# A change to a kernel

A Trainium2 kernel in raw Bass. Each change is traced through the code before it is run; then its result is given, and at the end why.

## The inputs

From the reference program:

~~~python
kernel_name = 'mk_xattn_ffn_d2_seqx_r4_ea1f86'
~~~

The reference program's inputs, by name, type and shape:

~~~text
x: float32 [16, 256, 512]
ctx_2048: float32 [16, 256, 512]
L0_xattn_theta_w: float32 [128, 256]
L0_xattn_theta_b: float32 [128]
L0_xattn_phi_w: float32 [128, 256]
L0_xattn_phi_b: float32 [128]
L0_xattn_g_w: float32 [128, 256]
L0_xattn_g_b: float32 [128]
L0_xattn_ln_gamma: float32 [128, 512]
L0_xattn_ln_beta: float32 [128, 512]
L0_xattn_out_w: float32 [256, 128]
L0_xattn_out_b: float32 [256]
L0_ffn_W_base: float32 [512, 512]
L0_ffn_b_base: float32 [512]
L0_ffn_W_router: float32 [8, 512]
L0_ffn_A_w: float32 [8, 8, 512]
L0_ffn_B_w: float32 [8, 512, 8]
L1_xattn_gamma: float32 []
L1_ffn_router_weight: float32 [512, 64]
L1_ffn_gate_proj: float32 [64, 512, 192]
L1_ffn_up_proj: float32 [64, 512, 192]
L1_ffn_down_proj: float32 [64, 192, 512]
~~~

## The kernel

This version passes the check below. Parts that the changes do not touch are left out, as marked.

~~~python
from contextlib import ExitStack
import numpy as np
import concourse.bass as bass
from concourse import mybir
ALU = mybir.AluOpType
ACT = mybir.ActivationFunctionType
X = mybir.AxisListType.X
F32 = mybir.dt.float32
F32R = mybir.dt.float32r
I32 = mybir.dt.int32
U32 = mybir.dt.uint32
P = 128
EPS = 1e-5
class Step:
    def __init__(self, line, run):
        self.line, self.run, self.waited, self.count = line, run, False, None
class Line:
    def __init__(self, sem):
        self.sem, self.items = sem, []
    def wait(self, *steps):
        for s in steps:
            if s is not None:
                s.waited = True
                self.items.append(("wait", s))
    def do(self, run, *after):
        self.wait(*after)
        self.last = Step(self, run)
        self.items.append(("do", self.last))
        return self.last
    def dma(self, run, done, *after):
        self.wait(*after)
        mark = done.next()
        self.items.append(("dma", (run, done.sem)))
        return mark
    def number(self):
        n = 0
        for kind, s in self.items:
            if kind == "do" and s.waited:
                n += 1
                s.count = n
    def play(self, engine):
        reached = {}
        for kind, s in self.items:
            if kind == "wait":
                sem, count = (s.line.sem, s.count) if isinstance(s, Step) else (s.sem, s.count)
                if reached.get(id(sem), 0) < count:
# ... lines 47 to 54 left out
class Mark:
    def __init__(self, sem, count):
        self.sem, self.count, self.waited = sem, count, True
class Arrivals:
    def __init__(self, sem):
        self.sem, self.count = sem, 0
    def next(self):
        self.count += 16
        return Mark(self.sem, self.count)
class Bank:
    def __init__(self, ap):
        self.ap, self.free = ap, []
class Ring:
    def __init__(self, banks):
        self.banks, self.n = banks, 0
    def take(self):
        self.n += 1
        return self.banks[(self.n - 1) % len(self.banks)]
def build(nc, a, out, slots_dram, dims):
    B, HALF, T, L, NHEAD, DQ, NE, NEXP, CAP, TOPK, NRANK = (
        dims[k] for k in ("B", "HALF", "T", "L", "NHEAD", "DQ", "NE", "NEXP", "CAP", "TOPK", "NRANK"))
    C = T // P
    NR = NE * NRANK
    NF = NR + 1
    ROWS = B * HALF * P
    INNER = dims["INNER"]
    IC = INNER // 2
    ROW = T + 1 + NEXP
    NSLOT = NEXP * CAP
    SCALE = float(DQ) ** -0.5
    SK = 3 * DQ
    SKM = SK + 2
    HPH = NHEAD // HALF
    stack = ExitStack()
    with stack:
        def sem(name):
            return stack.enter_context(nc.semaphore(name))
        def sb(name, shape, dt=F32, on=stack):
            return on.enter_context(nc.sbuf_tensor(name, shape, dt))
        PE, DVE, ACTE, POOL, SP = (Line(sem(n)) for n in ("pe_done", "dve_done", "act_done", "pool_done", "sp_done"))
        def arrivals(name):
            return Arrivals(sem(name))
        psum = [stack.enter_context(nc.psum_tensor(f"bank{i}", [P, 512], F32)) for i in range(8)]
        banks = [Bank(t) for t in psum]
        def mm(bank_ap, lhsT, rhs, start, stop, *after):
            return PE.do(lambda e: e.matmul(bank_ap, lhsT, rhs, start=start, stop=stop), *after)
        def tr(bank_ap, src, ident_ap, *after):
            return PE.do(lambda e: e.transpose(bank_ap, src, ident_ap), *after)
        small = ExitStack()
        stack.enter_context(small)
        ident = sb("ident", [P, P])
        ones = sb("ones", [P, P])
        def A(name, shape, dt=F32):
            return sb(name, shape, dt, small)
# ... lines 109 to 126 left out
        gamma1 = A("gamma1", [P, 1])
        rows = [A(f"row{i}", [P, HALF, ROW]) for i in range(2)]
        fill_row = rows[0]
        weights_in = arrivals("weights_in")
        def load(dst, src):
            return SP.dma(lambda e: e.dma_start(dst, src), weights_in)
        NX = 4
# ... lines 134 to 139 left out
        def load_batch(b):
            xb, cb = x_buf[b % NX], ctx_buf[b % 2]
            mx = SP.dma(lambda e: e.dma_start(xb[:, :, :], a["x"][b].rearrange("(h p) t -> p h t", p=P)),
                        x_in[b % NX], *x_free[b % NX])
            mc = SP.dma(lambda e: e.dma_start(cb[:, :, :], a["ctx"][b].rearrange("(h p) t -> p h t", p=P)),
                        ctx_in[b % 2], *ctx_free[b % 2])
            loaded[b] = (mx, mc)
# ... lines 147 to 159 left out
        load(route_w[:, :, :], a["route_w"].rearrange("(c p) o -> p c o", p=P))
        weights_ready = load(gamma1[:, :], a["gamma1"])
        q_st = [A(f"q_stack{i}", [SKM, NHEAD, T], F32R) for i in range(2)]
        k_st = [A(f"k_stack{i}", [SKM, NHEAD, T], F32R) for i in range(2)]
        v_t = [A(f"v_t{i}", [P, C, NHEAD, 2 * DQ]) for i in range(2)]
        max_col = [A(f"max_col{i}", [P, C, SKM]) for i in range(2)]
        m0 = POOL.do(lambda e: e.memset(ident[:, :], 0.0))
        ident_ok = POOL.do(lambda e: e.affine_select(out=ident[:, :], in_=ident[:, :], compare_op=ALU.not_equal,
                                                     fill=1.0, base=0, pattern=[[-1, P]], channel_multiplier=1), m0)
        ones_ok = POOL.do(lambda e: e.memset(ones[:, :], 1.0))
        mw_ok = POOL.do(lambda e: e.memset(mean_w[:, :], 1.0 / P))
        below_ok = POOL.do(lambda e: e.affine_select(out=below[:, :], in_=ones[:, :], compare_op=ALU.is_gt, fill=0.0,
                                                     base=0, pattern=[[1, P]], channel_multiplier=-1), ones_ok)
# ... lines 173 to 178 left out
        for c in range(2):
            dst = fill_row[:, c, T:T + 1].bitcast(I32)
            fill_ok = POOL.do(lambda e, d=dst, c=c: e.iota(d, pattern=[[0, 1]], base=ROWS + c * P,
                                                           channel_multiplier=1), f0)
        rn = POOL.do(lambda e: e.iota(row_no[:, :], pattern=[[P, 2]], base=0, channel_multiplier=1,
                                      allow_small_or_imprecise_dtypes=True))
        for i in range(2):
            POOL.do(lambda e, t=max_col[i]: e.memset(t[:, :, :], 0.0))
            consts_ok2 = POOL.do(lambda e, t=v_t[i]: e.memset(t[:, :, :, :], 1.0))
            consts_ok = DVE.do(lambda e, t=k_st[i]: e.memset(t[SK:SKM, :, :].bitcast(F32), 1.0))
        slots_filled = arrivals("slots_filled")
        EG = NEXP // 4
        for g in range(4):
            dst = slots_dram[g * EG * CAP:(g + 1) * EG * CAP, :].rearrange("(e c p) w -> p e c w", c=2, p=P)
            for e_ in range(EG):
                d = slots_dram[(g * EG + e_) * CAP:(g * EG + e_ + 1) * CAP, :].rearrange("(c p) w -> p c w", p=P)
                fm = SP.dma(lambda e, d=d: e.dma_start(d, fill_row[:, :, :]), slots_filled, fill_ok, f0)
        spare = out[ROWS:ROWS + CAP, :].rearrange("(c p) t -> p c t", p=P)
# ... lines 197 to 200 left out
        g_sb = A("g_sb", [P, T])
        prob = A("prob", [P, C, T])
        prob_t = A("prob_t", [P, C, T])
        lat = A("lat", [P, T])
        x_t = A("x_t", [P, HALF, C, P])
        x_t4 = A("x_t4", [P, HALF, C, P])
        hi = A("hi", [P, HALF, T], F32R)
        lo = A("lo", [P, HALF, T], F32R)
        row_stat = A("row_stat", [P, HALF, 6])
        row_mv = A("row_mv", [P, HALF, 2])
        row_rstd = A("row_rstd", [P, HALF])
# ... lines 212 to 226 left out
        gate = A("gate", [P, HALF, 2, NE])
        gated = A("gated", [P, HALF, NF])
        gated_t = A("gated_t", [NF, HALF, P])
        p_t = [A(f"p_t{i}", [P, T]) for i in range(4)]
        q_max = [A(f"q_max{i}", [P, C]) for i in range(2)]
        pair_sb = [A(f"pair_sb{i}", [P, T]) for i in range(2)]
        sum_inv = A("sum_inv", [P, C, 2])
        att_q = [A(f"att_q{i}", [P, C, 2, 2 * DQ]) for i in range(2)]
        r_max = A("r_max", [P, HALF])
        r_sum = A("r_sum", [P, HALF])
# ... lines 237 to 244 left out
        over = A("over", [P, HALF, NEXP])
        grid = A("grid", [P, HALF, NEXP])
        slot8 = A("slot8", [P, HALF, TOPK])
        slot_i = [A(f"slot_i{i}", [P, HALF, TOPK], I32) for i in range(2)]
        gated_one = DVE.do(lambda e: e.memset(gated[:, :, :], 1.0))
        seen_ok = DVE.do(lambda e: e.memset(seen[:, :], 0.0))
        for line in (PE, ACTE, DVE, POOL):
            line.wait(weights_ready, consts_ok, consts_ok2, ident_ok, below_ok, mw_ok, rn, gated_one, seen_ok)
        s_ring, st_ring, pv_ring = Ring(banks[0:2]), Ring(banks[2:4]), Ring(banks[4:5])
        prep_ring, side_ring = Ring(banks[5:7]), Ring(banks[7:8])
        last = {}
        g = last.get
        def norm_stats(src, st, m, r, ready):
            for i in range(HALF):
                s = DVE.do(lambda e, i=i: e.bn_stats(st[:, i, :], src[i]), *ready)
                agg = DVE.do(lambda e, i=i: e.bn_aggr(m[:, i, :], st[:, i, :]), s)
            v = POOL.do(lambda e: e.tensor_scalar(r[:, :], m[:, :, 1], EPS, None, ALU.add), agg)
            return POOL.do(lambda e: e.tensor_tensor(r[:, :], r[:, :], neg_half[:, :], ALU.pow), v)
        def norm_apply(src, dst, m, r, *after):
            for i in range(HALF):
                o = DVE.do(lambda e, i=i: e.tensor_scalar(dst[i], src[i], m[:, i, 0:1], r[:, i:i + 1],
                                                          ALU.subtract, ALU.mult), *after)
            return o
        def halves(t):
            return [t[:, i, 0:T] for i in range(HALF)]
        heads_done = []
        ready3 = {}
        k_in = [arrivals(f"k_in{i}") for i in range(2)]
        q_in = [arrivals(f"q_in{i}") for i in range(2)]
        def prepare(b):
            xb, cb = x_buf[b % NX], ctx_buf[b % 2]
            x_ok, c_ok = loaded[b]
            def split_hi(src, src_ok):
                return ACTE.do(lambda e: e.copy(hi[:, :, :], src), src_ok, g("stacked"))
            def stack_rows(dst, part, places, done, *after):
                for n in places:
                    for hq in range(HPH):
                        last["stacked"] = SP.dma(lambda e, n=n, hq=hq: e.dma_start(
                            dst[n * DQ:(n + 1) * DQ, hq:NHEAD:HPH, :].bitcast(F32),
                            part[hq * DQ:(hq + 1) * DQ, :, :].bitcast(F32)),
                            done, g(("s_mm", b - 2)), g(("st_mm", b - 2)), *after)
                return last["stacked"]
            def split_lo(src, h_ok):
                return DVE.do(lambda e: e.tensor_tensor(lo[:, :, :], src, hi[:, :, :].bitcast(F32), ALU.subtract),
                              h_ok, stacked)
            w = norm_stats(halves(xb), row_stat, row_mv, row_rstd, [x_ok])
            yield
            yield
            xn_ok = norm_apply(halves(xb), halves(xn), row_mv, row_rstd, w, g("xn_read"))
            yield
            def project(wt, src, dst, col, rdy):
                bk = prep_ring.take()
                for k in range(HALF):
                    m = mm(bk.ap[:, :], wt[:, k, :], src[:, k, :], k == 0, k == HALF - 1, rdy, *bk.free)
                s = ACTE.do(lambda e: e.activation(dst[:, :], bk.ap[:, :], ACT.Identity, bias=lat_b[:, col:col + 1]),
                            m, g("scores_mm"))
                bk.free = [s]
                return s
# ... lines 303 to 315 left out
            for c in range(C):
                bk = prep_ring.take()
                m = mm(bk.ap[:, :], theta[:, c * P:(c + 1) * P], phi[:, :], True, True, th_ok, phi_ok, *bk.free)
                r = DVE.do(lambda e, bk=bk, c=c: e.tensor_reduce(neg_max[:, c:c + 1], bk.ap[:, :], X, ALU.max), m,
                           g("latent_exp"))
                r = DVE.do(lambda e, c=c: e.tensor_scalar(neg_max[:, c:c + 1], neg_max[:, c:c + 1], -1.0, None,
                                                          ALU.mult), r)
                s = ACTE.do(lambda e, bk=bk, c=c: e.activation(prob[:, c, :], bk.ap[:, :], ACT.Exp,
                                                              bias=neg_max[:, c:c + 1], accum_out=exp_sum[:, c:c + 1]),
                            r, g("prob_tr"), g("exp_sum_read"))
                bk.free = [s]
                if c % 2 or c == 0:
                    yield
            last["scores_mm"], last["latent_exp"] = m, s
            r = DVE.do(lambda e: e.reciprocal(exp_sum[:, :], exp_sum[:, :]), s)
            norm = [DVE.do(lambda e, c=c: e.tensor_scalar(prob[:, c, :], prob[:, c, :], exp_sum[:, c:c + 1],
                                                          None, ALU.mult), r) for c in range(C)]
            last["exp_sum_read"] = norm[-1]
            yield
            for j in range(C):
                bk = prep_ring.take()
                for c in range(C):
                    m = tr(bk.ap[:, c * P:(c + 1) * P], prob[:, c, j * P:(j + 1) * P], ident[:, :], norm[c], *bk.free)
                s = ACTE.do(lambda e, bk=bk, j=j: e.copy(prob_t[:, j, :], bk.ap[:, :]), m, g("lat_mm"))
                bk.free = [s]
                if j % 2:
                    yield
            last["prob_tr"] = m
            bk = prep_ring.take()
            for j in range(C):
                m = mm(bk.ap[:, :], g_sb[:, j * P:(j + 1) * P], prob_t[:, j, :], j == 0, j == C - 1, s, g_ok, *bk.free)
# ... lines 347 to 359 left out
            for j2 in range(C // 2):
                bk = prep_ring.take()
                for j in range(2):
                    for k in range(HALF):
                        m = tr(bk.ap[:, (j * HALF + k) * P:(j * HALF + k + 1) * P],
                               cb[:, k, (2 * j2 + j) * P:(2 * j2 + j + 1) * P], ident[:, :], c_ok, *bk.free)
                for j in range(2):
                    s = ACTE.do(lambda e, bk=bk, j=j, j2=j2: e.activation(
                        v_t[b % 2][:, 2 * j2 + j, :, 0:DQ],
                        bk.ap[:, j * HALF * P:(j + 1) * HALF * P].rearrange("p (h d) -> p h d", d=DQ),
                        ACT.Copy, scale=gamma1[:, 0:1]), m, g(("pv_mm", b - 2)))
                bk.free = [s]
            vt_ok, ctx_tr = s, m
            stacked = g("stacked")
            h_ok = split_hi(cb[:, :, :], c_ok)
            stack_rows(k_st[b % 2], hi, (0, 1), k_in[b % 2], h_ok)
            yield
            k_read = split_lo(cb[:, :, :], h_ok)
            ks_ok = stack_rows(k_st[b % 2], lo, (2,), k_in[b % 2], k_read)
            yield
            bk = prep_ring.take()
# ... lines 381 to 412 left out
            for k in range(HALF):
                bk = prep_ring.take()
                for c in range(C):
                    m = tr(bk.ap[:, c * P:(c + 1) * P], xn[:, k, c * P:(c + 1) * P], ident[:, :], xn_ok, *bk.free)
                t_ok = ACTE.do(lambda e, bk=bk, k=k: e.copy(x_t[:, k, :, :],
                                                           bk.ap[:, :].rearrange("p (c q) -> p c q", c=C)),
                               m, g("ffn_mm"))
                bk.free = [t_ok]
            xn_read = m
            yield
            bk = prep_ring.take()
            W1 = NE + NR
            for k in range(HALF):
# ... lines 426 to 481 left out
            h_ok = split_hi(xn[:, :, :], xn_ok)
            stack_rows(q_st[b % 2], hi, (0, 2), q_in[b % 2], h_ok)
            yield
            last["xn_read"] = q_read = split_lo(xn[:, :, :], h_ok)
            qs_ok = stack_rows(q_st[b % 2], lo, (1,), q_in[b % 2], q_read)
            ready3[b] = (qs_ok, ks_ok, vt_ok, x2)
            yield
        pt_free = [None] * 4
        attended, rows_ok, col_ok = {}, {}, {}
        tails = []
        def score_chunk(H, c):
            b, h = divmod(H, NHEAD)
            qs_ok, ks_ok, _, _ = ready3[b]
            bk = s_ring.take()
            m = mm(bk.ap[:, :], q_st[b % 2][0:SK, h, c * P:(c + 1) * P], k_st[b % 2][0:SK, h, :], True, True,
                   qs_ok, ks_ok, *bk.free)
            last[("s_mm", b)] = m
            r = DVE.do(lambda e: e.tensor_reduce(q_max[H % 2][:, c:c + 1], bk.ap[:, :], X, ALU.max), m)
            bk.free = [r]
            if c == C - 1:
                mc = max_col[H % 2]
                m1 = DVE.do(lambda e: e.tensor_scalar(mc[:, :, SK].bitcast(F32R), q_max[H % 2][:, :], -1.0, None,
                                                      ALU.mult), r, g(("mc_tr", H % 2)))
                col_ok[H] = DVE.do(lambda e: e.scalar_tensor_tensor(out=mc[:, :, SK + 1], in0=q_max[H % 2][:, :],
                                                                    scalar=-1.0, in1=mc[:, :, SK], op0=ALU.mult,
                                                                    op1=ALU.subtract), m1)
        def max_rows(H):
            b, h = divmod(H, NHEAD)
            mc = max_col[H % 2]
            bk = side_ring.take()
            for c in range(C):
                m = tr(bk.ap[0:SKM, c * P:(c + 1) * P], mc[:, c, :], ident[:, :], col_ok[H], *bk.free)
            last[("mc_tr", H % 2)] = m
            s = ACTE.do(lambda e: e.copy(q_st[b % 2][SK:SKM, h, :], bk.ap[SK:SKM, :]), m, g(("st_mm", b - 2)))
            bk.free = [s]
            rows_ok[H] = s
        pv_bank = {}
        def key_chunk(H, j):
            b, h = divmod(H, NHEAD)
            bk = st_ring.take()
            m = mm(bk.ap[:, :], k_st[b % 2][0:SKM, h, j * P:(j + 1) * P], q_st[b % 2][0:SKM, h, :], True, True,
                   rows_ok[H], *bk.free)
            last[("st_mm", b)] = m
            slot = (H * C + j) % 4
            s = ACTE.do(lambda e: e.activation(p_t[slot][:, :], bk.ap[:, :], ACT.Exp, scale=SCALE), m, pt_free[slot])
            bk.free = [s]
            return H, j, slot, s
        def weighted(H, j, slot, s):
            b, h = divmod(H, NHEAD)
            if j == 0 and h % 2 == 0:
                pv_bank[H // 2] = pv_ring.take()
            pv = pv_bank[H // 2]
            base = 2 * DQ * (h % 2)
            m = mm(pv.ap[base:base + 2 * DQ, :], v_t[b % 2][:, j, h, :], p_t[slot][:, :], j == 0, j == C - 1, s,
                   ready3[b][2], *(pv.free if j == 0 and h % 2 == 0 else []))
            pt_free[slot] = m
            last[("pv_mm", b)] = m
            if j == C - 1:
                heads_done.append(H)
            if j == C - 1 and h % 2 == 1:
                pair = H // 2
                cp = ACTE.do(lambda e: e.copy(pair_sb[pair % 2][:, :], pv.ap[:, :]), m, g(("pair_tr", pair - 2)))
                pv.free = [cp]
                tails.append(finish_pair(pair, cp))
        def finish_pair(pair, cp):
            b, h = divmod(2 * pair, NHEAD)
            half, n = h // HPH, pair % 2
            bk = side_ring.take()
            for c in range(C):
                m = tr(bk.ap[:, c * P:(c + 1) * P], pair_sb[n][:, c * P:(c + 1) * P], ident[:, :], cp, *bk.free)
            last[("pair_tr", pair)] = m
            turned = bk.ap[:, :].rearrange("p (c i s d) -> p c i s d", c=C, i=2, s=2)
            r = DVE.do(lambda e: e.reciprocal(sum_inv[:, :, :], turned[:, :, :, 1, 0]), m)
            for c in range(C):
                o = DVE.do(lambda e, c=c: e.tensor_tensor(
                    att_q[half][:, c, n, :].rearrange("p (i d) -> p i d", i=2), turned[:, c, :, 0, :],
                    sum_inv[:, c, :].unsqueeze(2).to_broadcast([P, 2, DQ]), ALU.mult), r, g(("att_tr", half)))
            bk.free = [o]
            yield
            if n == 1:
                bk = side_ring.take()
                for c in range(C):
                    m = tr(bk.ap[:, c * P:(c + 1) * P], att_q[half][:, c, :, :].rearrange("p n w -> p (n w)"),
                           ident[:, :], o, *bk.free)
                last[("att_tr", half)] = m
                xb = x_buf[b % NX]
                x3 = DVE.do(lambda e: e.tensor_tensor(xb[:, half, :], bk.ap[:, :], xb[:, half, :], ALU.add), m,
                            ready3[b][3])
                bk.free = [x3]
                attended[(b, half)] = x3
            yield
# ... lines 573 to 663 left out
        def piece(gen):
            try:
                next(gen)
                return True
            except StopIteration:
                return False
        def run_all(gen):
            while piece(gen):
                pass
        AHEAD = 2
        SLOTS = NHEAD * C
        load_batch(1)
        run_all(prepare(0))
        for H in range(AHEAD):
# ... lines 678 to 680 left out
        preparing = prepare(1)
        preparing_batch = 1
        dispatching = None
        pending = None
        for n in range(B * SLOTS):
            b, s = divmod(n, SLOTS)
            H, j = divmod(n, C)
            if s == 8 and b + 2 < B:
                load_batch(b + 2)
            if s == SLOTS - AHEAD * C and preparing_batch == b + 1:
                run_all(preparing)
            now = key_chunk(H, j)
            for _ in range(2 if n % 4 == 0 else 1):
                if not piece(preparing) and preparing_batch + 1 < B and preparing_batch + 1 in loaded:
                    preparing_batch += 1
                    preparing = prepare(preparing_batch)
            if H + AHEAD < B * NHEAD:
                score_chunk(H + AHEAD, j)
            if tails and not piece(tails[0]):
                tails.pop(0)
            if pending is not None:
                weighted(*pending)
            pending = now
            if j == 2 and H + 1 < B * NHEAD:
                max_rows(H + 1)
            if s == 5 and b >= 1:
                if dispatching is not None:
                    run_all(dispatching)
                dispatching = dispatch(b - 1)
            if dispatching is not None:
                piece(dispatching)
        weighted(*pending)
        for tail in tails:
            run_all(tail)
        if dispatching is not None:
            run_all(dispatching)
        run_all(dispatch(B - 1))
        end_a = [PE.last, ACTE.last, DVE.last]
        sent_all = [m for m in sent_mark if m is not None]
        small.close()
        NB = 6
        W = lambda name, shape, dt=F32: sb(name, shape, dt)
        gu = [W(f"gate_up{i}", [P, C, 2 * INNER]) for i in range(NB)]
        dn = [W(f"down{i}", [IC, 2, T]) for i in range(NB)]
        xe = [W(f"x_slots{i}", [P, 2, ROW]) for i in range(NB)]
        xet = [W(f"x_slots_t{i}", [P, C, P]) for i in range(3)]
        act_g = [W(f"silu{i}", [P, INNER]) for i in range(2)]
        hid = [W(f"hidden{i}", [P, INNER]) for i in range(2)]
        hid_t = [W(f"hidden_t{i}", [IC, 2, P]) for i in range(2)]
        ye = [W(f"y_slots{i}", [P, 2, T]) for i in range(2)]
        e_in = [arrivals(f"expert_in{i}") for i in range(NB)]
        added = [arrivals(f"added{i}") for i in range(2)]
        xt_ring, gu_ring, ht_ring, y_ring = (Ring(banks[2 * i:2 * i + 2]) for i in range(4))
        e_mark, y_mark, added_mark = {}, {}, [None, None]
        xslot_read, gu_read, dn_read = {}, {}, {}
        SP.wait(*end_a, *sent_all, *[m for m in out_marks if m])
        def load_expert(e_):
            i = e_ % NB
            src = slots_dram[e_ * CAP:(e_ + 1) * CAP, :].rearrange("(c p) w -> p c w", p=P)
            SP.dma(lambda e: e.dma_start(gu[i][:, :, :], a["gate_up"][e_]), e_in[i], gu_read.get(e_ - NB))
            SP.dma(lambda e: e.dma_start(dn[i][:, :, :], a["down"][e_]), e_in[i], dn_read.get(e_ - NB))
            e_mark[e_] = SP.dma(lambda e: e.dma_start(xe[i][:, :, :], src), e_in[i], xslot_read.get(e_ - NB),
                                y_mark.get(e_ - NB))
        st = {}
        def turn(u):
            e_, s = divmod(u, 2)
            i = e_ % NB
            bk = xt_ring.take()
            for c in range(C):
                m = tr(bk.ap[:, c * P:(c + 1) * P], xe[i][:, s, c * P:(c + 1) * P], ident[:, :], e_mark[e_], *bk.free)
            o = DVE.do(lambda e: e.tensor_copy(xet[u % 3][:, :, :], bk.ap[:, :].rearrange("p (c q) -> p c q", c=C)), m,
                       st.get(("gu_mm", u - 3)))
            bk.free = [o]
            st[("xt", u)] = o
        def up(u):
            e_, s = divmod(u, 2)
            i = e_ % NB
            bk = gu_ring.take()
            for c in range(C):
                m = mm(bk.ap[:, 0:2 * INNER], xet[u % 3][:, c, :], gu[i][:, c, :], c == 0, c == C - 1, st[("xt", u)],
                       *bk.free)
            st[("gu_mm", u)] = gu_read[e_] = m
            o = ACTE.do(lambda e: e.activation(act_g[u % 2][:, :], bk.ap[:, 0:INNER], ACT.Silu), m,
                        st.get(("hid", u - 2)))
            h = DVE.do(lambda e: e.tensor_tensor(hid[u % 2][:, :], bk.ap[:, INNER:2 * INNER], act_g[u % 2][:, :],
                                                 ALU.mult), o, st.get(("hid_tr", u - 2)))
            bk.free = [h]
            st[("hid", u)] = h
        def turn_hidden(u):
            bk = ht_ring.take()
            for n in range(2):
                m = tr(bk.ap[0:IC, n * P:(n + 1) * P], hid[u % 2][:, n * IC:(n + 1) * IC], ident[:, :], st[("hid", u)],
                       *bk.free)
            st[("hid_tr", u)] = m
            o = ACTE.do(lambda e: e.copy(hid_t[u % 2][:, :, :], bk.ap[0:IC, 0:2 * P].rearrange("p (n q) -> p n q", n=2)),
                        m, st.get(("y_mm", u - 2)))
            bk.free = [o]
            st[("ht", u)] = o
        def down(u):
            e_, s = divmod(u, 2)
            i = e_ % NB
            bk = y_ring.take()
            for n in range(2):
                m = mm(bk.ap[:, :], hid_t[u % 2][:, n, :], dn[i][:, n, :], n == 0, n == 1, st[("ht", u)], *bk.free)
            st[("y_mm", u)] = dn_read[e_] = m
            o = ACTE.do(lambda e: e.activation(ye[e_ % 2][:, s, :], bk.ap[:, :], ACT.Copy,
                                               scale=xe[i][:, s, T + 1 + e_:T + 2 + e_]), m, added_mark[e_ % 2])
            bk.free = [o]
            st[("y", u)] = xslot_read[e_] = o
            if s == 1:
                prev = y_mark.get(e_ - 1)
                for q in range(2):
                    y_mark[e_] = POOL.dma(lambda e, q=q: e.indirect_dma_start(
                        out=out, out_offset=bass.IndirectOffsetOnAxis(ap=xe[i][:, q, T:T + 1].bitcast(U32), axis=0),
                        in_=ye[e_ % 2][:, q, :], in_offset=None, compute_op=ALU.add),
                        added[e_ % 2], o, st[("y", u - 1)], prev, e_mark[e_])
                added_mark[e_ % 2] = y_mark[e_]
        U = 2 * NEXP
        for e_ in range(min(NB - 2, NEXP)):
            load_expert(e_)
        for line in (DVE, ACTE, PE, POOL):
            line.wait(*end_a)
        for line in (DVE, ACTE):
            line.wait(*sent_all)
        for t in range(-3, U):
            if t >= 0 and t % 2 == 0 and t // 2 + NB - 2 < NEXP:
                load_expert(t // 2 + NB - 2)
            if 0 <= t + 3 < U:
                turn(t + 3)
            if 0 <= t + 2 < U:
                up(t + 2)
            if 0 <= t + 1 < U:
                turn_hidden(t + 1)
            if t >= 0:
                down(t)
        SP.wait(*[m for m in added_mark if m], *[m for m in out_marks if m], fill_mark, *sent_all)
        lines = (("tensor", PE), ("vector", DVE), ("scalar", ACTE), ("gpsimd", POOL), ("sync", SP))
        for _, line in lines:
            line.number()
        block = stack.enter_context(nc.Block())
        @block.tensor
        def _(e):
            PE.play(e)
        @block.vector
        def _(e):
            DVE.play(e)
        @block.scalar
        def _(e):
            ACTE.play(e)
        @block.gpsimd
        def _(e):
            POOL.play(e)
        @block.sync
        def _(e):
            SP.play(e)
def kernel(x, ctx_2048, L0_xattn_theta_w, L0_xattn_theta_b, L0_xattn_phi_w, L0_xattn_phi_b, L0_xattn_g_w,
# ... lines 837 to 842 left out
    B, rows, T = x.shape
    HALF = rows // P
    NE, NRANK, _ = L0_ffn_A_w.shape
    NEXP, D, INNER = L1_ffn_gate_proj.shape
    dims = dict(B=B, HALF=HALF, T=T, L=L0_xattn_theta_w.shape[0], NHEAD=8, DQ=rows // 8, NE=NE, NRANK=NRANK,
                NEXP=NEXP, CAP=2 * (2 * 512 * 8) // NEXP, TOPK=8, INNER=INNER, LORA_SCALE=16.0 / NRANK)
    CAP = dims["CAP"]
# ... lines 850 to 868 left out
    aps = {k[3:]: nc.dram_tensor(k, v.shape, mybir.dt.from_np(v.dtype), kind="ExternalInput").ap()
           for k, v in arrays.items()}
    out = nc.dram_tensor("out_rows", (B * rows + CAP, T), F32, kind="ExternalOutput").ap()
    slots = nc.dram_tensor("slot_rows", (NEXP * CAP, T + 1 + NEXP), F32, kind="Internal").ap()
# ... lines 873 to 876 left out
~~~

## The check

Each version is built for the chip and then run in the instruction-level simulator with its race detector on. The run must end, and the outputs must be finite and agree with the reference within bounds. A version can fail by a data race, a semaphore race, a deadlock, NaN or inf, wrong values, a read of memory that it has not written, or a refusal by the build. The simulator fills memory that was never written with NaN and refuses most reads of bytes that still belong to an earlier tile.

## Change 1, to the kernel above

~~~diff
--- before.py
+++ after.py
@@ -161,7 +161,9 @@
         weights_ready = load(gamma1[:, :], a["gamma1"])
         q_st = [A(f"q_stack{i}", [SKM, NHEAD, T], F32R) for i in range(2)]
         k_st = [A(f"k_stack{i}", [SKM, NHEAD, T], F32R) for i in range(2)]
-        v_t = [A(f"v_t{i}", [P, C, NHEAD, 2 * DQ]) for i in range(2)]
+        VW = 3 * DQ
+        v_t = [A(f"v_t{i}", [P, C, NHEAD, VW], F32R) for i in range(2)]
+        fold = A("fold", [VW, 2 * DQ])
         max_col = [A(f"max_col{i}", [P, C, SKM]) for i in range(2)]
         m0 = POOL.do(lambda e: e.memset(ident[:, :], 0.0))
         ident_ok = POOL.do(lambda e: e.affine_select(out=ident[:, :], in_=ident[:, :], compare_op=ALU.not_equal,
@@ -184,8 +186,12 @@
                                       allow_small_or_imprecise_dtypes=True))
         for i in range(2):
             POOL.do(lambda e, t=max_col[i]: e.memset(t[:, :, :], 0.0))
-            consts_ok2 = POOL.do(lambda e, t=v_t[i]: e.memset(t[:, :, :, :], 1.0))
+            consts_ok2 = POOL.do(lambda e, t=v_t[i]: e.memset(t[:, :, :, :].bitcast(F32), 1.0))
             consts_ok = DVE.do(lambda e, t=k_st[i]: e.memset(t[SK:SKM, :, :].bitcast(F32), 1.0))
+        fz = DVE.do(lambda e: e.memset(fold[:, :], 0.0))
+        f1 = DVE.do(lambda e: e.tensor_copy(fold[0:DQ, 0:DQ], ident[0:DQ, 0:DQ]), fz, ident_ok)
+        f2 = DVE.do(lambda e: e.tensor_copy(fold[DQ:2 * DQ, 0:DQ], ident[0:DQ, 0:DQ]), fz, ident_ok)
+        fold_ok = DVE.do(lambda e: e.tensor_copy(fold[2 * DQ:3 * DQ, DQ:2 * DQ], ident[0:DQ, 0:DQ]), fz, ident_ok)
         slots_filled = arrivals("slots_filled")
         EG = NEXP // 4
         for g in range(4):
@@ -202,10 +208,9 @@
         prob = A("prob", [P, C, T])
         prob_t = A("prob_t", [P, C, T])
         lat = A("lat", [P, T])
-        x_t = A("x_t", [P, HALF, C, P])
         x_t4 = A("x_t4", [P, HALF, C, P])
-        hi = A("hi", [P, HALF, T], F32R)
-        lo = A("lo", [P, HALF, T], F32R)
+        hi, lo = prob[:, 0:HALF, :].bitcast(F32R), prob[:, HALF:2 * HALF, :].bitcast(F32R)
+        x_t = prob_t[:, 0:HALF, :].rearrange("p k (c q) -> p k c q", c=C)
         row_stat = A("row_stat", [P, HALF, 6])
         row_mv = A("row_mv", [P, HALF, 2])
         row_rstd = A("row_rstd", [P, HALF])
@@ -227,10 +232,12 @@
         gate = A("gate", [P, HALF, 2, NE])
         gated = A("gated", [P, HALF, NF])
         gated_t = A("gated_t", [NF, HALF, P])
-        p_t = [A(f"p_t{i}", [P, T]) for i in range(4)]
+        p_all = [A(f"p_all{i}", [P, T]) for i in range(2)]
+        p_hi = [A(f"p_hi{i}", [P, T], F32R) for i in range(2)]
+        p_lo = [A(f"p_lo{i}", [P, T], F32R) for i in range(2)]
         q_max = [A(f"q_max{i}", [P, C]) for i in range(2)]
-        pair_sb = [A(f"pair_sb{i}", [P, T]) for i in range(2)]
-        sum_inv = A("sum_inv", [P, C, 2])
+        head_sb = [A(f"head_sb{i}", [VW, T]) for i in range(2)]
+        sum_inv = A("sum_inv", [P, 2, C])
         att_q = [A(f"att_q{i}", [P, C, 2, 2 * DQ]) for i in range(2)]
         r_max = A("r_max", [P, HALF])
         r_sum = A("r_sum", [P, HALF])
@@ -249,7 +256,7 @@
         gated_one = DVE.do(lambda e: e.memset(gated[:, :, :], 1.0))
         seen_ok = DVE.do(lambda e: e.memset(seen[:, :], 0.0))
         for line in (PE, ACTE, DVE, POOL):
-            line.wait(weights_ready, consts_ok, consts_ok2, ident_ok, below_ok, mw_ok, rn, gated_one, seen_ok)
+            line.wait(weights_ready, consts_ok, consts_ok2, fold_ok, f1, f2, ident_ok, below_ok, mw_ok, rn, gated_one, seen_ok)
         s_ring, st_ring, pv_ring = Ring(banks[0:2]), Ring(banks[2:4]), Ring(banks[4:5])
         prep_ring, side_ring = Ring(banks[5:7]), Ring(banks[7:8])
         last = {}
@@ -275,17 +282,17 @@
             xb, cb = x_buf[b % NX], ctx_buf[b % 2]
             x_ok, c_ok = loaded[b]
             def split_hi(src, src_ok):
-                return ACTE.do(lambda e: e.copy(hi[:, :, :], src), src_ok, g("stacked"))
+                return ACTE.do(lambda e: e.copy(hi, src), src_ok, g("stacked"), g("prob_tr"))
             def stack_rows(dst, part, places, done, *after):
                 for n in places:
                     for hq in range(HPH):
                         last["stacked"] = SP.dma(lambda e, n=n, hq=hq: e.dma_start(
                             dst[n * DQ:(n + 1) * DQ, hq:NHEAD:HPH, :].bitcast(F32),
-                            part[hq * DQ:(hq + 1) * DQ, :, :].bitcast(F32)),
+                            part[hq * DQ:(hq + 1) * DQ].bitcast(F32)),
                             done, g(("s_mm", b - 2)), g(("st_mm", b - 2)), *after)
                 return last["stacked"]
             def split_lo(src, h_ok):
-                return DVE.do(lambda e: e.tensor_tensor(lo[:, :, :], src, hi[:, :, :].bitcast(F32), ALU.subtract),
+                return DVE.do(lambda e: e.tensor_tensor(lo, src, hi.bitcast(F32), ALU.subtract),
                               h_ok, stacked)
             w = norm_stats(halves(xb), row_stat, row_mv, row_rstd, [x_ok])
             yield
@@ -322,7 +329,7 @@
                                                           ALU.mult), r)
                 s = ACTE.do(lambda e, bk=bk, c=c: e.activation(prob[:, c, :], bk.ap[:, :], ACT.Exp,
                                                               bias=neg_max[:, c:c + 1], accum_out=exp_sum[:, c:c + 1]),
-                            r, g("prob_tr"), g("exp_sum_read"))
+                            r, g("prob_tr"), g("exp_sum_read"), g("stacked"))
                 bk.free = [s]
                 if c % 2 or c == 0:
                     yield
@@ -336,7 +343,7 @@
                 bk = prep_ring.take()
                 for c in range(C):
                     m = tr(bk.ap[:, c * P:(c + 1) * P], prob[:, c, j * P:(j + 1) * P], ident[:, :], norm[c], *bk.free)
-                s = ACTE.do(lambda e, bk=bk, j=j: e.copy(prob_t[:, j, :], bk.ap[:, :]), m, g("lat_mm"))
+                s = ACTE.do(lambda e, bk=bk, j=j: e.copy(prob_t[:, j, :], bk.ap[:, :]), m, g("lat_mm"), g("ffn_mm"))
                 bk.free = [s]
                 if j % 2:
                     yield
@@ -364,11 +371,15 @@
                         m = tr(bk.ap[:, (j * HALF + k) * P:(j * HALF + k + 1) * P],
                                cb[:, k, (2 * j2 + j) * P:(2 * j2 + j + 1) * P], ident[:, :], c_ok, *bk.free)
                 for j in range(2):
-                    s = ACTE.do(lambda e, bk=bk, j=j, j2=j2: e.activation(
-                        v_t[b % 2][:, 2 * j2 + j, :, 0:DQ],
-                        bk.ap[:, j * HALF * P:(j + 1) * HALF * P].rearrange("p (h d) -> p h d", d=DQ),
-                        ACT.Copy, scale=gamma1[:, 0:1]), m, g(("pv_mm", b - 2)))
+                    src = bk.ap[:, j * HALF * P:(j + 1) * HALF * P].rearrange("p (h d) -> p h d", d=DQ)
+                    vj = v_t[b % 2][:, 2 * j2 + j]
+                    s = ACTE.do(lambda e, src=src, vj=vj: e.activation(vj[:, :, 0:DQ], src, ACT.Copy,
+                                                                      scale=gamma1[:, 0:1]), m, g(("pv_mm", b - 2)))
+                    s = DVE.do(lambda e, src=src, vj=vj: e.scalar_tensor_tensor(
+                        out=vj[:, :, DQ:2 * DQ], in0=src, scalar=gamma1[:, 0:1], in1=vj[:, :, 0:DQ].bitcast(F32),
+                        op0=ALU.mult, op1=ALU.subtract), s)
                 bk.free = [s]
+                yield
             vt_ok, ctx_tr = s, m
             stacked = g("stacked")
             h_ok = split_hi(cb[:, :, :], c_ok)
@@ -416,7 +427,7 @@
                     m = tr(bk.ap[:, c * P:(c + 1) * P], xn[:, k, c * P:(c + 1) * P], ident[:, :], xn_ok, *bk.free)
                 t_ok = ACTE.do(lambda e, bk=bk, k=k: e.copy(x_t[:, k, :, :],
                                                            bk.ap[:, :].rearrange("p (c q) -> p c q", c=C)),
-                               m, g("ffn_mm"))
+                               m, g("ffn_mm"), g("lat_mm"))
                 bk.free = [t_ok]
             xn_read = m
             yield
@@ -486,7 +497,7 @@
             qs_ok = stack_rows(q_st[b % 2], lo, (1,), q_in[b % 2], q_read)
             ready3[b] = (qs_ok, ks_ok, vt_ok, x2)
             yield
-        pt_free = [None] * 4
+        all_free, hi_free, lo_free = [None] * 2, [None] * 2, [None] * 2
         attended, rows_ok, col_ok = {}, {}, {}
         tails = []
         def score_chunk(H, c):
@@ -522,40 +533,54 @@
             m = mm(bk.ap[:, :], k_st[b % 2][0:SKM, h, j * P:(j + 1) * P], q_st[b % 2][0:SKM, h, :], True, True,
                    rows_ok[H], *bk.free)
             last[("st_mm", b)] = m
-            slot = (H * C + j) % 4
-            s = ACTE.do(lambda e: e.activation(p_t[slot][:, :], bk.ap[:, :], ACT.Exp, scale=SCALE), m, pt_free[slot])
-            bk.free = [s]
-            return H, j, slot, s
-        def weighted(H, j, slot, s):
+            n = (H * C + j) % 2
+            sa = ACTE.do(lambda e: e.activation(p_all[n][:, :], bk.ap[:, :], ACT.Exp, scale=SCALE), m, all_free[n])
+            sh = ACTE.do(lambda e: e.activation(p_hi[n][:, :], bk.ap[:, :], ACT.Exp, scale=SCALE), hi_free[n])
+            bk.free = [sh]
+            line = POOL if n else DVE
+            sl = line.do(lambda e: e.tensor_tensor(p_lo[n][:, :], p_all[n][:, :], p_hi[n][:, :].bitcast(F32),
+                                                   ALU.subtract), sa, sh, lo_free[n])
+            all_free[n] = sl
+            return H, j, n, sh, sl
+        def weighted_hi(H, j, n, sh, sl):
             b, h = divmod(H, NHEAD)
-            if j == 0 and h % 2 == 0:
-                pv_bank[H // 2] = pv_ring.take()
-            pv = pv_bank[H // 2]
-            base = 2 * DQ * (h % 2)
-            m = mm(pv.ap[base:base + 2 * DQ, :], v_t[b % 2][:, j, h, :], p_t[slot][:, :], j == 0, j == C - 1, s,
-                   ready3[b][2], *(pv.free if j == 0 and h % 2 == 0 else []))
-            pt_free[slot] = m
+            if j == 0:
+                pv_bank[H] = pv_ring.take()
+            pv = pv_bank[H]
+            m = mm(pv.ap[0:VW, :], v_t[b % 2][:, j, h, :], p_hi[n][:, :], j == 0, False, sh, ready3[b][2],
+                   *(pv.free if j == 0 else []))
+            hi_free[n] = m
+        def weighted_lo(H, j, n, sh, sl):
+            b, h = divmod(H, NHEAD)
+            pv = pv_bank[H]
+            m = mm(pv.ap[0:VW, :], v_t[b % 2][:, j, h, :], p_lo[n][:, :], False, j == C - 1, sl)
+            lo_free[n] = m
             last[("pv_mm", b)] = m
             if j == C - 1:
                 heads_done.append(H)
-            if j == C - 1 and h % 2 == 1:
-                pair = H // 2
-                cp = ACTE.do(lambda e: e.copy(pair_sb[pair % 2][:, :], pv.ap[:, :]), m, g(("pair_tr", pair - 2)))
+                cp = ACTE.do(lambda e: e.copy(head_sb[H % 2][:, :], pv.ap[0:VW, :]), m, g(("fold_mm", H - 2)))
                 pv.free = [cp]
-                tails.append(finish_pair(pair, cp))
-        def finish_pair(pair, cp):
+                head_copied[H] = cp
+                if h % 2 == 1:
+                    tails.append(finish_pair(H // 2, head_copied[H - 1], cp))
+        head_copied = {}
+        def finish_pair(pair, *copied):
             b, h = divmod(2 * pair, NHEAD)
             half, n = h // HPH, pair % 2
             bk = side_ring.take()
-            for c in range(C):
-                m = tr(bk.ap[:, c * P:(c + 1) * P], pair_sb[n][:, c * P:(c + 1) * P], ident[:, :], cp, *bk.free)
-            last[("pair_tr", pair)] = m
-            turned = bk.ap[:, :].rearrange("p (c i s d) -> p c i s d", c=C, i=2, s=2)
-            r = DVE.do(lambda e: e.reciprocal(sum_inv[:, :, :], turned[:, :, :, 1, 0]), m)
-            for c in range(C):
-                o = DVE.do(lambda e, c=c: e.tensor_tensor(
-                    att_q[half][:, c, n, :].rearrange("p (i d) -> p i d", i=2), turned[:, c, :, 0, :],
-                    sum_inv[:, c, :].unsqueeze(2).to_broadcast([P, 2, DQ]), ALU.mult), r, g(("att_tr", half)))
+            W2 = 2 * DQ
+            for i in range(2):
+                for c in range(C):
+                    at = (i * C + c) * W2
+                    m = mm(bk.ap[:, at:at + W2], head_sb[i][:, c * P:(c + 1) * P], fold[:, :], True, True, copied[i],
+                           *bk.free)
+                last[("fold_mm", 2 * pair + i)] = m
+            turned = bk.ap[:, :].rearrange("p (i c w) -> p i c w", i=2, c=C)
+            r = DVE.do(lambda e: e.reciprocal(sum_inv[:, :, :], turned[:, :, :, DQ]), m)
+            for i in range(2):
+                o = DVE.do(lambda e, i=i: e.tensor_tensor(
+                    att_q[half][:, :, n, i * DQ:(i + 1) * DQ], turned[:, i, :, 0:DQ],
+                    sum_inv[:, i, :].unsqueeze(2).to_broadcast([P, C, DQ]), ALU.mult), r, g(("att_tr", half)))
             bk.free = [o]
             yield
             if n == 1:
@@ -681,7 +706,7 @@
         preparing = prepare(1)
         preparing_batch = 1
         dispatching = None
-        pending = None
+        pending = []
         for n in range(B * SLOTS):
             b, s = divmod(n, SLOTS)
             H, j = divmod(n, C)
@@ -698,9 +723,11 @@
                 score_chunk(H + AHEAD, j)
             if tails and not piece(tails[0]):
                 tails.pop(0)
-            if pending is not None:
-                weighted(*pending)
-            pending = now
+            if pending:
+                weighted_hi(*pending[0])
+            if len(pending) == 2:
+                weighted_lo(*pending.pop())
+            pending.insert(0, now)
             if j == 2 and H + 1 < B * NHEAD:
                 max_rows(H + 1)
             if s == 5 and b >= 1:
@@ -709,7 +736,9 @@
                 dispatching = dispatch(b - 1)
             if dispatching is not None:
                 piece(dispatching)
-        weighted(*pending)
+        weighted_hi(*pending[0])
+        weighted_lo(*pending.pop())
+        weighted_lo(*pending.pop())
         for tail in tails:
             run_all(tail)
         if dispatching is not None:
@@ -718,15 +747,17 @@
         end_a = [PE.last, ACTE.last, DVE.last]
         sent_all = [m for m in sent_mark if m is not None]
         small.close()
-        NB = 6
+        NB = 5
         W = lambda name, shape, dt=F32: sb(name, shape, dt)
         gu = [W(f"gate_up{i}", [P, C, 2 * INNER]) for i in range(NB)]
         dn = [W(f"down{i}", [IC, 2, T]) for i in range(NB)]
         xe = [W(f"x_slots{i}", [P, 2, ROW]) for i in range(NB)]
-        xet = [W(f"x_slots_t{i}", [P, C, P]) for i in range(3)]
+        gu_hi, gu_lo = ([W(f"gate_up_{part}{i}", [P, C, 2 * INNER], F32R) for i in range(2)] for part in ("hi", "lo"))
+        dn_hi, dn_lo = ([W(f"down_{part}{i}", [IC, 2, T], F32R) for i in range(2)] for part in ("hi", "lo"))
+        xt_hi, xt_lo = ([W(f"x_slots_t_{part}{i}", [P, C, P], F32R) for i in range(3)] for part in ("hi", "lo"))
         act_g = [W(f"silu{i}", [P, INNER]) for i in range(2)]
         hid = [W(f"hidden{i}", [P, INNER]) for i in range(2)]
-        hid_t = [W(f"hidden_t{i}", [IC, 2, P]) for i in range(2)]
+        ht_hi, ht_lo = ([W(f"hidden_t_{part}{i}", [IC, 2, P], F32R) for i in range(2)] for part in ("hi", "lo"))
         ye = [W(f"y_slots{i}", [P, 2, T]) for i in range(2)]
         e_in = [arrivals(f"expert_in{i}") for i in range(NB)]
         added = [arrivals(f"added{i}") for i in range(2)]
@@ -748,18 +779,32 @@
             bk = xt_ring.take()
             for c in range(C):
                 m = tr(bk.ap[:, c * P:(c + 1) * P], xe[i][:, s, c * P:(c + 1) * P], ident[:, :], e_mark[e_], *bk.free)
-            o = DVE.do(lambda e: e.tensor_copy(xet[u % 3][:, :, :], bk.ap[:, :].rearrange("p (c q) -> p c q", c=C)), m,
-                       st.get(("gu_mm", u - 3)))
-            bk.free = [o]
-            st[("xt", u)] = o
+            st[("xt", u)] = split(bk, bk.ap[:, :].rearrange("p (c q) -> p c q", c=C), xt_hi[u % 3][:, :, :],
+                                  xt_lo[u % 3][:, :, :], m, st.get(("gu_mm", u - 3)))
+        def split(bk, src, hi_, lo_, m, free):
+            h = ACTE.do(lambda e: e.copy(hi_, src), m, free)
+            l = DVE.do(lambda e: e.tensor_tensor(lo_, src, hi_.bitcast(F32), ALU.subtract), h)
+            bk.free = [l]
+            return l
+        def split_weights(e_):
+            i, w = e_ % NB, e_ % 2
+            h = ACTE.do(lambda e: e.copy(gu_hi[w][:, :, :], gu[i][:, :, :]), e_mark[e_], gu_mm.get(e_ - 2))
+            gu_read[e_] = gu_ok[e_] = DVE.do(lambda e: e.tensor_tensor(
+                gu_lo[w][:, :, :], gu[i][:, :, :], gu_hi[w][:, :, :].bitcast(F32), ALU.subtract), h)
+            h = DVE.do(lambda e: e.tensor_copy(dn_hi[w][:, :, :], dn[i][:, :, :]), e_mark[e_], dn_mm.get(e_ - 2))
+            dn_read[e_] = dn_ok[e_] = POOL.do(lambda e: e.tensor_tensor(
+                dn_lo[w][:, :, :], dn[i][:, :, :], dn_hi[w][:, :, :].bitcast(F32), ALU.subtract), h)
+        gu_ok, dn_ok, gu_mm, dn_mm = {}, {}, {}, {}
         def up(u):
             e_, s = divmod(u, 2)
             i = e_ % NB
             bk = gu_ring.take()
-            for c in range(C):
-                m = mm(bk.ap[:, 0:2 * INNER], xet[u % 3][:, c, :], gu[i][:, c, :], c == 0, c == C - 1, st[("xt", u)],
-                       *bk.free)
-            st[("gu_mm", u)] = gu_read[e_] = m
+            w = e_ % 2
+            pairs = [(x_, w_, c) for c in range(C) for x_, w_ in ((xt_hi, gu_hi), (xt_hi, gu_lo), (xt_lo, gu_hi))]
+            for n, (x_, w_, c) in enumerate(pairs):
+                m = mm(bk.ap[:, 0:2 * INNER], x_[u % 3][:, c, :], w_[w][:, c, :], n == 0, n == len(pairs) - 1,
+                       st[("xt", u)], gu_ok[e_], *bk.free)
+            st[("gu_mm", u)] = gu_mm[e_] = m
             o = ACTE.do(lambda e: e.activation(act_g[u % 2][:, :], bk.ap[:, 0:INNER], ACT.Silu), m,
                         st.get(("hid", u - 2)))
             h = DVE.do(lambda e: e.tensor_tensor(hid[u % 2][:, :], bk.ap[:, INNER:2 * INNER], act_g[u % 2][:, :],
@@ -772,17 +817,18 @@
                 m = tr(bk.ap[0:IC, n * P:(n + 1) * P], hid[u % 2][:, n * IC:(n + 1) * IC], ident[:, :], st[("hid", u)],
                        *bk.free)
             st[("hid_tr", u)] = m
-            o = ACTE.do(lambda e: e.copy(hid_t[u % 2][:, :, :], bk.ap[0:IC, 0:2 * P].rearrange("p (n q) -> p n q", n=2)),
-                        m, st.get(("y_mm", u - 2)))
-            bk.free = [o]
-            st[("ht", u)] = o
+            st[("ht", u)] = split(bk, bk.ap[0:IC, 0:2 * P].rearrange("p (n q) -> p n q", n=2), ht_hi[u % 2][:, :, :],
+                                  ht_lo[u % 2][:, :, :], m, st.get(("y_mm", u - 2)))
         def down(u):
             e_, s = divmod(u, 2)
             i = e_ % NB
             bk = y_ring.take()
-            for n in range(2):
-                m = mm(bk.ap[:, :], hid_t[u % 2][:, n, :], dn[i][:, n, :], n == 0, n == 1, st[("ht", u)], *bk.free)
-            st[("y_mm", u)] = dn_read[e_] = m
+            w = e_ % 2
+            pairs = [(h_, w_, c) for c in range(2) for h_, w_ in ((ht_hi, dn_hi), (ht_hi, dn_lo), (ht_lo, dn_hi))]
+            for n, (h_, w_, c) in enumerate(pairs):
+                m = mm(bk.ap[:, :], h_[u % 2][:, c, :], w_[w][:, c, :], n == 0, n == len(pairs) - 1, st[("ht", u)],
+                       dn_ok[e_], *bk.free)
+            st[("y_mm", u)] = dn_mm[e_] = m
             o = ACTE.do(lambda e: e.activation(ye[e_ % 2][:, s, :], bk.ap[:, :], ACT.Copy,
                                                scale=xe[i][:, s, T + 1 + e_:T + 2 + e_]), m, added_mark[e_ % 2])
             bk.free = [o]
@@ -802,9 +848,12 @@
             line.wait(*end_a)
         for line in (DVE, ACTE):
             line.wait(*sent_all)
+        split_weights(0)
         for t in range(-3, U):
             if t >= 0 and t % 2 == 0 and t // 2 + NB - 2 < NEXP:
                 load_expert(t // 2 + NB - 2)
+            if t % 2 == 1 and (t + 5) // 2 < NEXP:
+                split_weights((t + 5) // 2)
             if 0 <= t + 3 < U:
                 turn(t + 3)
             if 0 <= t + 2 < U:
~~~

### Trace

**Step 1, the hunks.**
- `v_t`: last axis `VW = 3 * DQ`, F32R; new `fold` [VW, 2*DQ].
- Constants: `v_t` memset through a bitcast; `fz`, `f1`, `f2`, `fold_ok` on DVE.
- `hi`, `lo` become views of `prob`; `x_t` a view of `prob_t`.
- `p_t` (4 buffers) becomes `p_all`, `p_hi`, `p_lo` (2 each); `pair_sb` becomes `head_sb`; `sum_inv` is reshaped.
- Preamble waits gain `fold_ok`, `f1`, `f2`.
- Waits on `prob_tr`, `stacked`, `ffn_mm`, `lat_mm` are added for the views.
- `v_t` fill: an ACT high part, a DVE low part, one more yield.
- `key_chunk`: two Exps and a subtraction; `weighted` becomes `weighted_hi` and `weighted_lo`; `finish_pair` folds by matmul.
- `pending` becomes a list of two; the drain changes.
- Expert phase: `NB = 5`, hi/lo buffers, `split`, `split_weights`, triple products in `up` and `down`, and calls of `split_weights`.

**Step 2, shapes and fold.** The `(h d)` rearrangement and `HALF*P` = 8*DQ give, for two halves, DQ = 32 and VW = 96. `prob[:, 0:HALF, :]` and `prob[:, HALF:2 * HALF, :]` are disjoint for C = 4 (the old `p (c i s d)` view of a 512-column bank agrees). `fold` rows start at 0, 32, 64; each `tensor_copy` waits for `fz` and `ident_ok`. PE, ACTE, DVE and POOL then wait for all three. Fold matmuls use `at = (i * C + c) * 64`, ending at 512, so one bank. Each is a single start/stop group in its own columns, so clearing the bits loses nothing. `head_sb` is 96 rows against 96 rows of `fold`. This closes.

**Step 3, v_t.** The memset writes all 96 columns. ACT then writes 0:32, and DVE writes 32:64 after waiting for `s`. Columns 64:96 remain ones. `vt_ok` is the last DVE step, which follows the ACT steps. DVE has one PSUM tensor input (`src`) and one SBUF input, which is legal. The Pool subtractions read and write SBUF only.

**Step 4, the aliases.** Can latent `prob` overwrite `hi` while DMAs read it? The Exp waits for `g("stacked")`. Can `split_hi` overwrite `prob` during its transposes? It waits for `prob_tr`. `lo` is written by DVE after `h_ok`, so after those transposes too. For `x_t` the waits on `lat_mm` and `ffn_mm` cover the two directions in printed lines; part of the users are left out, so no more is claimed there.

**Step 5, space.** Phase A: `v_t` +8 KiB, `fold` +256 B, `x_t` -4, `hi`/`lo` -8, `p_*` +4, `head_sb` +0: growth is small. Phase B depends on INNER; IC is at most 128 because it is a partition count. With INNER = 256: gate/up 40 KiB, down 20, `xe` about 21, split weights 48, `xt` 12, others 16, in all about 157 KiB. That is well below the about 208 KiB usable.

**Step 6, p_all and p_hi.** At n, `sa` waits for `all_free[n % 2]`, the subtraction of n-2, which also read `p_hi`. `sh` follows `sa` on ScalarE, a strict FIFO queue, and waits for `hi_free`. Was `weighted_hi` of n-2 already emitted? It is emitted in trip n-1, so `hi_free` is current. This closes.

**Step 7, p_lo.** Is `lo_free` as current?
- Trip 0: `key_chunk` 0 makes `sl0` into `p_lo[0]`; pending = [0].
- Trip 1: `sl1` into `p_lo[1]`; `weighted_hi(0)`; pending = [1, 0].
- Trip 2: `now = key_chunk(H, j)` comes first and makes `sl2` into `p_lo[0]` with `lo_free[0]` still None. Only later in this trip does `weighted_lo(*pending.pop())` emit the matmul that reads `p_lo[0]` for chunk 0.

So the write `sl2` carries no wait for the read of chunk 0. In a middle trip n, `lo_free[n]` holds the reader of n-4, while that of n-2 is still unemitted.

Does another edge order them? `sl2` waits for `sa` and `sh`, which wait for key matmul 2, ahead of `weighted_lo(0)` on PE. The reader waits only for `sl0`, by its own `sl` argument. Neither waits for the other. A preparation piece could add a PE wait on later DVE work in some trips, but that would place the overwrite before the read, giving wrong weights. Pool writes the odd slot, with even fewer incidental edges from PE. Two buffers are one too few for this emission order: an unordered access.

**Step 8, the PV bank.** `pv_ring` is still `Ring(banks[4:5])`, one bank. Trip 5 emits `weighted_hi` of chunk 4 (H = 1, j = 0, start True) before `weighted_lo` of chunk 3 (H = 0, j = 3). `pv.free` is still empty then. The start clears the bank's written bits and overwrites head 0's sum; the low product of head 0 adds onto head 1's. Then `cp` reads bank 4 for `head_sb[0]`. In trip 6 `weighted_hi` of chunk 5 has j = 1 and so skips `pv.free`; its `sh` precedes `cp` on ACT. The loop's own lines give no wait for `cp`: a read and a write of one bank without order, besides certainly wrong values. After odd heads, the fold matmul's wait on `copied` comes first and orders it.

**Step 9, expert weights.** `split_weights((t + 5) // 2)` at t = -1 handles expert 2 in slot 0. `gu_mm.get(0)` is from `up(0)` at t = -2, but `up(1)`, also reading `gu_hi[0]`, is emitted later at t = -1, with waits `xt` 1 and `gu_ok[0]` only. So ACT's write to `gu_hi[0]` is unordered with it. `dn_mm.get(0)` is None, since `down(0)` comes at t = 0; Pool's write of `dn_lo[0]` has no order with `down(0)` either.

**Step 10, drain and cycles.** The drain does hi(last), lo(last-1), lo(last): complete. Every printed wait names an already emitted step, so no cycle appears.

**Step 11, weighing.** Three separate reuses are unguarded. The earliest is `p_lo`, from trip 2 on; the PV bank follows at trip 5, the expert weights at t = -1. Values would be wrong too, but the comparison comes only after the run, and the detector should report the unordered accesses during it. A data race is the forecast.

Verdict before the run: it fails with a data race (chance of passing: 2 in 100).

### Result

The version failed with a data race.

~~~text
PsumBankConflict: PSUM bank conflict (core 0): DVE READ(bank5) and the earlier Activation READ(bank5) both use PSUM bank 5, partitions 0-31, and nothing orders them: the earlier instruction is Activation instruction #13 and engine DVE is only synchronized with Activation instructions through #12.
Prior Instruction I-16694 : ACT Activation out=[dt.float32r@v_t0_set+768:[[3072, 128], [96, 8], [1, 32]]] in=[dt.float32@bank5_set+256:[[512, 128], [1, 256]], 0, dt.float32@gamma1_set:[[1, 128], [1, 1]], 0] func=ActivationFunctionType.Copy  update:S[act_done]++1
Current Instruction I-10124 : DVE TensorScalarPtr wait:S[act_done]>=12 out=[dt.float32r@v_t0_set+32:[[3072, 128], [96, 8], [1, 32]]] in=[dt.float32@bank5_set:[[512, 128], [1, 256]], dt.float32@gamma1_set:[[1, 128], [1, 1]], dt.float32@v_t0_set:[[3072, 128], [96, 8], [1, 32]]] op0=AluOpType.mult reverse0=False op1=AluOpType.subtract reverse1=False apply_transpose=False is_tensor_scalar_addr=False is_scalar_tensor_tensor=True is_tensor_tensor_scan=False negate_second_output=False 
~~~

## Trying a fix

DVE reads bank5 while Activation #13 also reads it. #13 writes `v_t0_set+768` (8 * 96, so `j` = 1); DVE waits only for #12 and writes `v_t0_set+32` (`j` = 0). The added `DVE.do` inside `for j in range(2)` set this off: it follows the first copy, while ScalarE's second copy has no wait for it. Disjoint columns still share the bank. Trace step 3 checked bytes, not banks. Repair: finish both ScalarE reads, then start both VectorE reads; their last step already frees the bank. The reuses found in steps 7, 8 and 9 remain behind this message, so their missing order is mended too: `weighted_lo` precedes `weighted_hi` and `key_chunk`, and `split_weights` runs after the old slot's last readers are emitted.

~~~diff
--- before.py
+++ after.py
@@ -376,4 +376,7 @@
                     s = ACTE.do(lambda e, src=src, vj=vj: e.activation(vj[:, :, 0:DQ], src, ACT.Copy,
                                                                       scale=gamma1[:, 0:1]), m, g(("pv_mm", b - 2)))
+                for j in range(2):
+                    src = bk.ap[:, j * HALF * P:(j + 1) * HALF * P].rearrange("p (h d) -> p h d", d=DQ)
+                    vj = v_t[b % 2][:, 2 * j2 + j]
                     s = DVE.do(lambda e, src=src, vj=vj: e.scalar_tensor_tensor(
                         out=vj[:, :, DQ:2 * DQ], in0=src, scalar=gamma1[:, 0:1], in1=vj[:, :, 0:DQ].bitcast(F32),
@@ -715,4 +718,8 @@
             if s == SLOTS - AHEAD * C and preparing_batch == b + 1:
                 run_all(preparing)
+            if len(pending) == 2:
+                weighted_lo(*pending.pop())
+            if pending:
+                weighted_hi(*pending[0])
             now = key_chunk(H, j)
             for _ in range(2 if n % 4 == 0 else 1):
@@ -724,8 +731,4 @@
             if tails and not piece(tails[0]):
                 tails.pop(0)
-            if pending:
-                weighted_hi(*pending[0])
-            if len(pending) == 2:
-                weighted_lo(*pending.pop())
             pending.insert(0, now)
             if j == 2 and H + 1 < B * NHEAD:
@@ -853,6 +856,6 @@
             if t >= 0 and t % 2 == 0 and t // 2 + NB - 2 < NEXP:
                 load_expert(t // 2 + NB - 2)
-            if t % 2 == 1 and (t + 5) // 2 < NEXP:
-                split_weights((t + 5) // 2)
+            if t % 2 == 0 and 0 < t // 2 + 1 < NEXP:
+                split_weights(t // 2 + 1)
             if 0 <= t + 3 < U:
                 turn(t + 3)
~~~

The first VectorE read waits for both ScalarE reads. In trip n the low product of n-2 precedes `key_chunk`, so `lo_free` is current; at head changes its copy precedes the next start. Expert e is split at t = 2e-2, after `up(2e-3)` and `down(2e-3)` and before `up(2e)`. No buffer is added, and every new wait names an emitted step. Left-out users of the aliased buffers and accuracy remain the risks; passing is more likely than not. Chance of passing: 76 in 100.

The patched version passed the check.

The run confirms the patch as a whole in the simulator; it was not run on a chip. It cures the fault by ordering the bank reads. The hunks for steps 7 to 9 were not tested alone. VectorE's first part can no longer run beside ScalarE's second, which is the overlap at fault. The low product now precedes the next key matmul, and the gate/up split is emitted later than the old slot's readers require. The try's "t = 2e-2" holds from expert 1 on; expert 0 is still split before the loop.

## Why change 1 failed

The Trainium skill's page on PSUM decides the case: two engines may not use one bank and quadrant together, even when both only read and their columns are disjoint. It measures a raised error and mostly wrong data for ScalarE against VectorE reads, so a chip could show both where the reads overlap in time. Before the change only ScalarE read this bank in the fill.

The trace in hindsight. The forecast was right, but by a wrong cause: step 11 rested on `p_lo`, the PV bank and the expert weights, and the reported pair was never tested. Step 3 asked who writes `v_t` and whether each instruction's operands are legal, not which engines read the bank together.

Step 11 is false in "The earliest is `p_lo`, from trip 2 on", taken as the first fault: the fill is a fourth place, and it is emitted earlier, in `run_all(prepare(0))`.

The faults of steps 7 to 9 follow from printed code, but no run shows them. The patched version has none of them: `weighted_lo` precedes `weighted_hi`, both precede `key_chunk`, and `split_weights` of an expert follows the `up` and `down` calls that read its slot before. The printed 3072 and 96 confirm step 2's shapes. Step 5's INNER = 256 was assumed, and its figure for `xe` is a little low: the load into `[P, 2, ROW]` needs CAP = 256, so NEXP is 64 and the five buffers take about 22.5 KiB. The total becomes about 159 KiB and still fits.

To carry over. When a second engine is added as a reader of a PSUM bank inside a loop over parts of that bank, check the first engine's next trip against the second engine's current one. Accesses of two engines to one bank and 32-partition quadrant need an order between them, reads on disjoint columns included; accesses to different banks or quadrants do not conflict.
